# A change to a kernel

A Trainium2 kernel in raw Bass. Each change is traced through the code before it is run; then its result is given, and at the end why.

## The inputs

From the reference program:

~~~python
kernel_name = 'mk_conv_preact_d4_conv_nhwc384_d2d9ba'
~~~

The reference program's inputs, by name, type and shape:

~~~text
x: float32 [8, 8, 11, 384]
L0_conv_knowledge_mask: complex64 [8, 11, 384, 384]
L0_conv_polarization: float32 [8]
L0_conv_gauss_mean: float32 [8]
L0_conv_gauss_std: float32 [8]
L1_conv_knowledge_mask: complex64 [8, 11, 384, 384]
L1_conv_polarization: float32 [8]
L1_conv_gauss_mean: float32 [8]
L1_conv_gauss_std: float32 [8]
L2_conv_knowledge_mask: complex64 [8, 11, 384, 384]
L2_conv_polarization: float32 [8]
L2_conv_gauss_mean: float32 [8]
L2_conv_gauss_std: float32 [8]
L3_conv_knowledge_mask: complex64 [8, 11, 384, 384]
L3_conv_polarization: float32 [8]
L3_conv_gauss_mean: float32 [8]
L3_conv_gauss_std: float32 [8]
~~~

## The kernel

This version passes the check below. Parts that the changes do not touch are left out, as marked.

~~~python
import numpy as np
import concourse.bass as bass
import concourse.mybir as mybir
from contextlib import ExitStack
F32 = mybir.dt.float32
ALU = mybir.AluOpType
ACT = mybir.ActivationFunctionType
AX = mybir.AxisListType
B, N, C, S = 8, 8, 11, 384
LAYERS = 4
P = 128
BI = B * N
HALF = S // 2 + 1
REST = HALF - P
PAD = 2 * P
SCH = S // P
G, GE = 32, S // 32
TILES = N * C * LAYERS
RAW = 8
PIECE = 2
PIECES = -(-C // PIECE)
AHEAD = 5
SLOT = 256
TINY = 1e-17
GN_EPS = 1e-5
TWO_PI_HI = 6.28125
TWO_PI_LO = 2 * np.pi - 6.28125
ROUND = 12582912.0
COLS = {}
_at = 0
for _name, _n in (("ident", P), ("fold", P), ("samebatch", P), ("rows2", P), ("groupmean", BI),
                  ("batchof", P), ("nodeof", P), ("spread8", P), ("onehot", N), ("same", P), ("ones", P)):
    COLS[_name] = (_at, _n)
    _at += _n
NCONST = _at
def constants():
    t = np.zeros((P, NCONST), np.float32)
    def put(name, m):
        a = COLS[name][0]
        t[:m.shape[0], a:a + m.shape[1]] = m
# ... lines 41 to 46 left out
    put("rows2", np.tile(np.eye(BI), (1, 2)))
    put("groupmean", (b[:BI, None] == b[None, :BI]) / (N * C * GE))
    put("batchof", (b[:BI, None] == jb[None, :]) * 1.0)
    put("nodeof", ((b[:BI, None] == jb[None, :]) & (i[:BI, None] == jj[None, :])) * 1.0)
    put("spread8", (np.arange(N)[:, None] == i[None, :]) * 1.0)
    put("onehot", (i[:BI, None] == np.arange(N)[None, :]) * 1.0)
    put("same", ((jri[:, None] == ri[None, :]) & (jb[:, None] == b[None, :])) * 1.0)
    put("ones", np.ones((1, P)))
    s = np.arange(S)
    ang = 2 * np.pi * ((s[:, None] * s[None, :]) % S) / S
    dft = np.stack([np.cos(ang), -np.sin(ang)], 1).reshape(SCH, P, 2, S).transpose(1, 0, 2, 3)
    w = np.where((s == 0) | (s == S // 2), 1.0, 2.0)[:, None, None] / (S * N)
    inv = np.stack([np.cos(ang), -np.sin(ang)], 1) * w
    idft = np.zeros((P, 2, 2, S))
# ... lines 61 to 65 left out
def smear_layers(nc, x, masks, pols, means, stds, const_d, dft_d, idft_d, out):
    ctx = ExitStack()
    with ctx:
        def sb(name, *shape):
            return ctx.enter_context(nc.sbuf_tensor(name, list(shape), F32))
        def ps(name, *shape):
            return ctx.enter_context(nc.psum_tensor(name, list(shape), F32))
        def sem(name):
            return ctx.enter_context(nc.semaphore(name))
# ... lines 75 to 94 left out
        sig = sb("sig", P, SCH, 3 * BI)
        sigY = sb("sigY", P, 2, 3 * BI)
        signext = sb("signext", P, SCH, 3 * BI)
        xT = sb("xT", P, SCH, BI)
        xall = sb("xall", BI, C + 2, S)
        xn = sb("xn", P, S)
        scr = sb("scr", P, PIECE, S)
        gsum = sb("gsum", BI, C, G)
        gtmp = scr[0:BI, 0, 0:C * G].rearrange("p (c g) -> p c g", g=G)
        gtot = sb("gtot", P, G)
        vpart = sb("vpart", BI, PIECES, G)
        mean = sb("mean", BI, G)
        rstd = sb("rstd", BI, G)
        dc = sb("dc", BI, C)
# ... lines 109 to 118 left out
        dft = sb("dft", P, SCH, 2, S)
        idft = sb("idft", P, 2, 2, S)
        tiny2 = sb("tiny2", P, 1)
        gneps = sb("gneps", P, 1)
        pcol0 = sb("pcol0", N, 3, LAYERS)
        prow0 = sb("prow0", 1, 3, LAYERS, N)
        pcol = sb("pcol", P, 5, LAYERS)
        prow = sb("prow", P, 5, LAYERS, N)
        ptmp = sb("ptmp", P, 2, LAYERS * N)
        lcol = sb("lcol", P, 3)
        lrow = sb("lrow", P, 3, N)
        QT = ps("QT", P, SCH, 512)
        PA = ps("PA", P, 1024)
        PB = ps("PB", P, 1024)
        X = ps("X", P, 512)
        def con(name, rows):
            a, n = COLS[name]
            return cst[0:rows, a:a + n]
        ident = con("ident", P)
        SM = X[:, 0:HALF]
        TM = X[0:2 * B, SLOT:SLOT + HALF]
        raw_loaded = [sem(f"raw_loaded{k}") for k in range(RAW)]
        consts_loaded = sem("consts_loaded")
        memset_done = sem("memset_done")
        squares_ready = sem("squares_ready")
        qsum_ready = sem("qsum_ready")
        qT_ready = sem("qT_ready")
# ... lines 146 to 151 left out
        szT_ready = sem("szT_ready")
# ... lines 153 to 155 left out
        rT_ready = sem("rT_ready")
# ... lines 157 to 160 left out
        tmrow_ready = sem("tmrow_ready")
        acc_done = sem("acc_done")
        Et_re_ready = sem("Et_re_ready")
# ... lines 164 to 167 left out
        trig_in = sem("trig_in")
        trig_out = sem("trig_out")
        gtot_ready = sem("gtot_ready")
        mean_psum = sem("mean_psum")
        mean_ready = sem("mean_ready")
        centred = sem("centred")
        centred_sq = sem("centred_sq")
        vtot_ready = sem("vtot_ready")
        var_psum = sem("var_psum")
        rstd_ready = sem("rstd_ready")
# ... lines 178 to 188 left out
        sigY_ready = sem("sigY_ready")
# ... lines 190 to 194 left out
        Yt_ready = sem("Yt_ready")
# ... lines 196 to 199 left out
        dve_gate = sem("dve_gate")
        x_final = sem("x_final")
        stored = sem("stored")
        class Tally:
            def __init__(self, per_layer, per_c):
                self.per_layer, self.per_c, self.n, self.base = per_layer, per_c, 0, 0
            def layer(self, l):
                if isinstance(self.base, int):
                    self.start = self.base + self.n
                self.base, self.n = l * (self.per_layer + C * self.per_c) + self.start, 0
            def channel(self, c):
                assert self.n == self.per_layer, (self.n, self.per_layer)
                self.base, self.n = self.base + self.per_layer + c * self.per_c, 0
            def end(self):
                assert self.n == self.per_c, (self.n, self.per_c)
            def next(self):
                self.n += 1
                return self.base + (self.n - 1)
# ... lines 218 to 220 left out
        def past(n):
            return n + 1
        def wait(eng, s, value):
            if not isinstance(value, int) or value > 0:
                eng.wait_ge(s, value)
        def prologue(step):
            for g in range(-AHEAD, 0):
                step(0, g)
        block = ctx.enter_context(nc.Block())
        @block.sync
        def _(eng):
            def load(l, n, j, t):
                eng.dma_start(raw[:, j % RAW, :, :],
                              masks[l][j, n].rearrange("(m p) f -> p m f", p=P)).then_inc(raw_loaded[j % RAW], 16)
            for s in from_one:
                eng.sem_inc(s, 1)
            eng.sem_inc(szT_ready, 1)
            load(0, 0, 0, 0)
            eng.dma_start(cst[:, :], const_d).then_inc(consts_loaded, 16)
            eng.dma_start(xall[:, 1:C + 1, :], x.rearrange("b i c s -> (b i) c s")).then_inc(consts_loaded, 16)
            for j in range(1, 4):
                load(0, 0, j, j)
            for k, par in enumerate((pols, means, stds)):
                for l in range(LAYERS):
                    eng.dma_start(pcol0[:, k, l:l + 1], par[l].rearrange("(i o) -> i o", o=1)).then_inc(consts_loaded, 16)
                    eng.dma_start(prow0[:, k, l, :], par[l].rearrange("(o i) -> o i", o=1)).then_inc(consts_loaded, 16)
            eng.dma_start(dft[:, :, :, :].rearrange("p a b s -> p (a b s)"), dft_d).then_inc(consts_loaded, 16)
            eng.dma_start(idft[:, :, :, :].rearrange("p a b s -> p (a b s)"), idft_d).then_inc(consts_loaded, 16)
            for j in range(4, RAW):
                load(0, 0, j, j)
            def gather(it, j, finishes):
                eng.wait_ge(tmrow_ready, past((it - 1) * N + j + 1))
                if j == 0:
                    eng.sem_inc(load_gate, 1)
# ... lines 255 to 267 left out
            for j in range(N):
# ... lines 269 to 271 left out
                gather(LAYERS * C, j, LAYERS * C + LAYERS - 1)
            eng.wait_ge(x_final, past((C + 1) * LAYERS))
            eng.dma_start(out.rearrange("b i c s -> (b i) c s"), xall[:, 1:C + 1, :]).then_inc(stored, 16)
            eng.wait_ge(stored, 16)
            for j in range(AHEAD):
                eng.wait_ge(raw_loaded[j], 16 * (TILES // RAW + 1))
        N_CONST_LOADS = 4 + 2 * 3 * LAYERS
        @block.scalar
        def _(eng):
            eng.preload_act_table_set("natural_log_exp_and_others")
            eng.wait_ge(consts_loaded, 16 * N_CONST_LOADS)
            eng.wait_ge(memset_done, 1)
            eng.wait_ge(trig_in, 1)
            eng.activation(pcol[:, 3:5, :], ptmp[:, 0:2, 0:LAYERS], ACT.Sin).then_inc(trig_out, 1)
            eng.wait_ge(trig_in, 2)
            eng.activation(prow[:, 3:5, :, :].rearrange("p a l i -> p a (l i)"), ptmp[:, :, :],
                           ACT.Sin).then_inc(trig_out, 1)
            eng.preload_act_table_set("natural_log_exp_and_others")
            def take_squares(t, j):
                eng.wait_ge(raw_loaded[j % RAW], (t - (j % RAW)) * 2 + 16)
                wait(eng, qsum_ready, t)
                eng.activation(squares[:, :, :], raw[:, j % RAW, :, :], ACT.Square).then_inc(squares_ready, 1)
            def inverse_magnitude(t, j):
# ... lines 295 to 306 left out
            def rows_of_sz(t, j, c):
                eng.wait_ge(szb_ready, past(t + 1))
                eng.wait_ge(prod_ready, past(t))
                eng.activation(szrow[:, :, :], PA[:, 0:2 * HALF], ACT.Copy,
                               scale=mixcol[:, c, j:j + 1]).then_inc(szrow_ready, 1)
            def step(base, j, c=None):
                t = base + j
                if c is not None:
                    if j == 3:
                        fetch_x(c[1])
                    if j == 4:
                        fetch_sig(c[1], c[2])
                    rows_of_sz(t, j, c[0])
                if j + 2 >= 0:
                    exponentials(t + 2, j + 2)
                if j + 3 >= 0:
                    inverse_magnitude(t + 3, j + 3)
                take_squares(t + 5, j + 5)
            def fetch_x(f):
                eng.wait_ge(xT_psum, past(f + 1))
                eng.wait_ge(sig_psum, past(f))
                eng.activation(xT[:, :, :], PB[:, 0:S].rearrange("p (k r) -> p k r", r=P)[:, :, 0:BI],
                               ACT.Copy).then_inc(xT_ready, 1)
            def fetch_sig(f, copies):
                eng.wait_ge(sig_psum, past(f + 1))
                eng.wait_ge(sig_ready, past(copies))
                view = PB[:, 0:SCH * 2 * BI].rearrange("p (a b) -> p a b", a=SCH)
                eng.activation(signext[:, :, BI:3 * BI], view, ACT.Copy)
                eng.activation(signext[:, :, 0:BI], view[:, :, BI:2 * BI], ACT.Copy, scale=-1.0).then_inc(signext_ready, 1)
            prologue(step)
            with eng.Fori(0, LAYERS) as l:
                eng.wait_ge(mean_psum, l + 1)
                eng.activation(mean[:, :], PA[0:BI, 0:G], ACT.Copy).then_inc(mean_ready, 1)
                for k in range(PIECES):
                    n = min(PIECE, C - PIECE * k)
                    eng.wait_ge(centred, PIECES * l + k + 1)
                    eng.activation(scr[0:BI, 0:n, :], scr[0:BI, 0:n, :], ACT.Square).then_inc(centred_sq, 1)
                eng.wait_ge(var_psum, l + 1)
                eng.activation(rstd[:, :], PB[0:BI, 0:G], ACT.Ln, bias=gneps[0:BI, 0:1]).then_inc(act_done, 1)
                eng.wait_ge(act_done, 4 * l + 1)
                eng.activation(rstd[:, :], rstd[:, :], ACT.Exp, scale=-0.5).then_inc(rstd_ready, 1)
                eng.wait_ge(corr_ready, l + 1)
                eng.activation(mixcol[:, :, :], mixcol[:, :, :], ACT.Square).then_inc(act_done, 1)
                eng.activation(mixrow[:, :, :], mixrow[:, :, :], ACT.Square).then_inc(act_done, 1)
                eng.wait_ge(act_done, 4 * l + 3)
                eng.activation(mixcol[:, :, :], mixcol[:, :, :], ACT.Exp, scale=-0.5).then_inc(act_done, 1)
                eng.activation(mixrow[:, :, :], mixrow[:, :, :], ACT.Exp, scale=-0.5).then_inc(mix_exp, 1)
                fetch_x(l * (C + 1))
                fetch_sig(l * (C + 1), l * (C + 1))
                with eng.Fori(0, C) as c:
                    it = l * C + c
# ... lines 358 to 383 left out
            def step(base, j, f=None):
                t = base + j
                if f is not None and j > 0:
                    sum_over_j(t - 1, j - 1, f)
                if j + 4 >= 0:
                    sum_squares(t + 4, j + 4)
                if j + 2 >= 0:
                    weights(t + 2, j + 2)
# ... lines 392 to 408 left out
        def _(eng):
            def turn(out, in_):
                k = in_.shape[0]
                return eng.transpose(out, in_, cst[0:k, 0:k])
            eng.wait_ge(consts_loaded, 16 * N_CONST_LOADS)
            eng.matmul(PA[:, 0:3 * LAYERS], con("spread8", N), pcol0[:, :, :], start=True, stop=True)
            eng.matmul(PA[:, 64:64 + 3 * LAYERS * N], con("ones", 1), prow0[:, :, :, :],
                       start=True, stop=True).then_inc(params_ready, 1)
            def rows_of_sz(t):
                eng.wait_ge(szT_ready, t + 1)
                eng.wait_ge(Et_re_ready, t + 1)
                for u in range(2):
                    for k, n in ((0, P), (1, REST)):
                        last = turn(PA[:, u * HALF + k * P:u * HALF + k * P + n], szx[0:n, k, (1 - u) * BI:(3 - u) * BI])
                last.then_inc(szb_ready, 1)
# ... lines 424 to 437 left out
            def transpose_raw(t, j, ri):
                if ri == 0:
                    wait(eng, szrow_ready, t)
                else:
                    eng.wait_ge(En_ready, t + 1)
                bank = (PA, PB)[ri]
                v = raw[:, j % RAW, :, :].rearrange("p m (t r) -> p m t r", r=2)
# ... lines 445 to 448 left out
            def products_sm(t, j):
                eng.wait_ge(En_ready, t + 1)
                wait(eng, prod_ready, past(t))
                wait(eng, tmrow_ready, past(t))
                for m in range(SCH):
                    for ri in range(2):
                        eng.matmul(SM, sig[:, m, (1 - ri) * BI:(3 - ri) * BI], En[:, j % 2, ri, m, :],
                                   start=(m == 0 and ri == 0), stop=(m == SCH - 1 and ri == 1))
            def products_tm(t, j):
                eng.wait_ge(Et_ready, past(t + 1))
                for k in range(SCH):
                    for ri in range(2):
                        last = eng.matmul(TM, szT[:, j % 2, k, (1 - ri) * B:(3 - ri) * B], Et[:, j % 2, ri, k, :],
                                          start=(k == 0 and ri == 0), stop=(k == SCH - 1 and ri == 1))
                last.then_inc(smtm_ready, 1)
            PER_CHANNEL = (1, 2, 3, 4)
            def step(base, j, it=None, f=None):
                t = base + j
                if it is not None:
                    between(t, j, it, f)
                if it is not None:
                    if j == 0:
                        eng.wait_ge(sig_ready, past(f + 1))
                    rows_of_sz(t)
                    if j in PER_CHANNEL:
                        products_sm(t, j)
                    before_weights(j, it, f)
# ... lines 476 to 487 left out
            def fetch_x(f):
                eng.wait_ge(xn_ready, f + 1)
                for k in range(SCH):
                    last = turn(PB[:, k * P:(k + 1) * P], xn[:, k * P:(k + 1) * P])
                last.then_inc(xT_psum, 1)
            def fetch_sig(f):
                eng.wait_ge(xT_ready, f + 1)
                for m in range(SCH):
                    for ri in range(2):
                        for k in range(SCH):
                            last = eng.matmul(PB[:, (2 * m + ri) * BI:(2 * m + ri + 1) * BI], dft[:, k, ri, m * P:(m + 1) * P],
                                              xT[:, k, :], start=(k == 0), stop=(k == SCH - 1))
                last.then_inc(sig_psum, 1)
            def finish_smears(it):
                eng.wait_ge(mixB_ready, past(it))
                for slot in tm_gathered:
                    eng.wait_ge(slot, past(8 * N * it))
                for k in range(2):
                    last = eng.matmul(PB[:, k * P:(k + 1) * P], tmall[:, k * P:(k + 1) * P], mixB[:, :], start=True, stop=True)
                last.then_inc(t1_psum, 1)
                eng.wait_ge(acc_done, past(it * N))
                for k in range(2):
                    for ri in range(2):
                        a = 512 + k * P + ri * BI
                        last = eng.matmul(PB[:, a:a + BI], acc[:, ri, k * P:(k + 1) * P], con("fold", P)[:, ri * BI:(ri + 1) * BI],
                                          start=True, stop=True)
                last.then_inc(ya_psum, 1)
# ... lines 515 to 542 left out
                    eng.wait_ge(signext_ready, f + 2)
            eng.wait_ge(params_read, 1)
            prologue(step)
            with eng.Fori(0, LAYERS) as l:
                eng.wait_ge(gtot_ready, l + 1)
                eng.wait_ge(Et_re_ready, l * C * N + 1)
                eng.wait_ge(x_final, past(l * (C + 1)))
                eng.matmul(PA[0:BI, 0:G], con("groupmean", P), gtot[:, :], start=True, stop=True).then_inc(mean_psum, 1)
                eng.wait_ge(vtot_ready, l + 1)
                eng.wait_ge(Et_ready, past(l * C * N + 1))
                eng.matmul(PB[0:BI, 0:G], con("groupmean", P), gtot[:, :], start=True, stop=True).then_inc(var_psum, 1)
                eng.wait_ge(dchot_ready, l + 1)
                eng.matmul(PA[:, 0:C * N], con("samebatch", BI), dchot[:, :, :], start=True, stop=True)
                eng.matmul(PA[:, 96:96 + C], con("rows2", BI), dc[:, :], start=True, stop=True)
                eng.matmul(PA[:, 128:128 + C * N], con("batchof", BI), dchot[:, :, :], start=True, stop=True)
                eng.matmul(PA[:, 224:224 + C], con("nodeof", BI), dc[:, :], start=True, stop=True).then_inc(nb_psum, 1)
                fetch_x(l * (C + 1))
                fetch_sig(l * (C + 1))
                with eng.Fori(0, C) as c:
                    it = l * C + c
                    for j in range(N):
                        step(it * N, j, it, it + l)
                eng.wait_ge(Et_re_ready, (l + 1) * C * N + 1)
                eng.wait_ge(Et_ready, past((l + 1) * C * N + 1))
                finish_smears((l + 1) * C)
                finish_y(l * (C + 1) + C)
        @block.vector
        def _(eng):
            chain = Tally(per_layer=21, per_c=2 * N + 1)
            def then(ins):
                n = chain.next()
                ins.then_inc(dve_done, 1)
                eng.wait_ge(dve_done, n + 1)
            eng.memset(tiny2[:, :], TINY * TINY)
# ... lines 577 to 583 left out
            eng.memset(gneps[:, :], GN_EPS).then_inc(memset_done, 1)
            eng.wait_ge(memset_done, 1)
            eng.wait_ge(params_ready, 1)
            for k, (src, dst, n, w) in enumerate(((PA[:, 0:3 * LAYERS], pcol[:, 0:3, :], P, LAYERS),
                                                  (PA[:, 64:64 + 3 * LAYERS * N],
                                                   prow[:, 0:3, :, :], P, LAYERS * N))):
                v = dst.rearrange("p a l -> p (a l)") if k == 0 else dst.rearrange("p a l i -> p (a l i)")
                ins = eng.tensor_copy(v, src)
                then(ins)
                pol, std = v[:, 0:w], v[:, 2 * w:3 * w]
                r, turns = ptmp[0:n, 0, 0:w], ptmp[0:n, 1, 0:w]
                then(eng.reciprocal(std, std))
                then(eng.tensor_scalar(turns, pol, 1 / (2 * np.pi), ROUND, ALU.mult, ALU.add))
                then(eng.tensor_scalar(turns, turns, ROUND, None, ALU.subtract))
                then(eng.scalar_tensor_tensor(r, turns, -TWO_PI_HI, pol, ALU.mult, ALU.add))
                then(eng.scalar_tensor_tensor(r, turns, -TWO_PI_LO, r, ALU.mult, ALU.add))
                then(eng.tensor_scalar(r, r, 3.1415925, -3.1415925, ALU.min, ALU.max))
                then(eng.tensor_scalar(turns, r, -1.0, None, ALU.mult))
                then(eng.tensor_tensor(turns, turns, r, ALU.max))
                then(eng.tensor_scalar(turns, turns, -1.0, np.pi / 2, ALU.mult, ALU.add))
                eng.tensor_scalar(turns, turns, 1.0, None, ALU.mult).then_inc(trig_in, 1)
                eng.wait_ge(trig_out, k + 1)
            eng.tensor_copy(zinv[:, 0:1], tiny2[:, :]).then_inc(params_read, 1)
            def magnitudes(t, j):
                eng.wait_ge(rinv_ready, t + 1)
                wait(eng, w_ready, t - 1)
                eng.sem_inc(dve_gate, 1)
                for k in range(SCH):
                    last = eng.tensor_tensor_reduce(expT[:, j % 2, k, :], QT[:, k, 0:S], wT[:, j % 4, k, :], 1.0, 0.0,
                                                    ALU.mult, ALU.max, kmax[:, j % 4, k:k + 1])
                last.then_inc(kmax_done, 1)
                eng.wait_ge(kmax_done, t + 1)
                eng.tensor_scalar(negk[:, j % 4, :], kmax[:, j % 4, :], -1.0, None, ALU.mult).then_inc(negk_ready, 1)
            def scaled_signal(t, j, signal):
                eng.wait_ge(exp_ready, t + 1)
                eng.wait_ge(szb_ready, past(t))
                then(eng.reciprocal(zinv[:, :], zsum[:, j % 4, :]))
                v = signal[:, :, :].rearrange("p k (q i) -> p k q i", i=N)[:, :, :, j]
                then(eng.tensor_tensor(szT[:, j % 2, :, :], v, zinv[:, :].unsqueeze(2).to_broadcast([P, SCH, 3 * B]), ALU.mult))
                return eng.tensor_copy(szx[:, :, :].rearrange("p k (q i) -> p k q i", i=N),
                                       szT[:, j % 2, 0:2, :].unsqueeze(3).to_broadcast([P, 2, 3 * B, N]))
# ... lines 625 to 632 left out
            def mask_transposed(t, j, ri):
                eng.wait_ge(rT_ready, 2 * t + ri + 1)
                w = wT[:, j % 4, :, 0:HALF]
                if ri == 0:
                    eng.scalar_tensor_tensor(Et[:, j % 2, 0, :, :], view(PA), TINY, w, ALU.add, ALU.mult).then_inc(Et_re_ready, 1)
                else:
                    eng.tensor_tensor(Et[:, j % 2, 1, :, :], view(PB), w, ALU.mult).then_inc(Et_ready, 1)
# ... lines 640 to 664 left out
            def finish_x(f, row):
                eng.wait_ge(y_psum, past(f + 1))
                eng.wait_ge(x_kept, past(f))
                eng.tensor_tensor(xall[:, row, :], xall[:, row, :], PB[0:BI, 0:S], ALU.add).then_inc(x_final, 1)
            def take_signal(t, f, it=None):
                eng.wait_ge(signext_ready, f + 1)
                if it is not None:
                    scaled_signal(t, 0, signext).then_inc(szT_ready, 1)
                    eng.wait_ge(Yt_ready, past(f))
                    eng.sem_inc(dve_gate, 1)
                    eng.tensor_copy(sigY[:, :, :], sig[:, 0:2, :]).then_inc(sigY_ready, 1)
                    eng.wait_ge(sigY_ready, past(it + 1))
                else:
                    then(scaled_signal(t, 0, signext))
                eng.tensor_copy(sig[:, :, :], signext[:, :, :]).then_inc(sig_ready, 1)
            def fetch(f, c):
                wait(eng, xT_psum, past(f))
                def gv(a):
                    return a.rearrange("p (g e) -> p g e", e=GE)
                def gb(a):
                    return a.unsqueeze(2).to_broadcast([BI, G, GE])
                then(eng.tensor_tensor(gv(xn[0:BI, :]), gv(xall[:, c + 1, :]), gb(mean[:, :]), ALU.subtract))
                eng.tensor_tensor(gv(xn[0:BI, :]), gv(xn[0:BI, :]), gb(rstd[:, :]), ALU.mult).then_inc(xn_ready, 1)
                eng.wait_ge(xn_ready, f + 1)
                eng.scalar_tensor_tensor(xall[:, c + 1, :], xn[0:BI, :], keep[:, :].unsqueeze(2)[:, c, :], xall[:, c + 1, :],
                                         ALU.mult, ALU.add).then_inc(x_kept, 1)
            def step(base, j, it=None, f=None, row=None):
                t = base + j
                if it is not None:
                    if j > 0:
                        products(t - 1, j - 1)
                    if j == 1:
                        finish_smears(f, it)
                    if j == 2:
                        fetch(f + 1, row + 1)
                        finish_x(f, row)
                if j + 2 >= 0:
                    magnitudes(t + 2, j + 2)
                if j + 1 >= 0:
                    mask_natural(t + 1, j + 1)
                    mask_transposed(t + 1, j + 1, 0)
                    mask_transposed(t + 1, j + 1, 1)
                if it is not None and j < N - 1:
                    if j == 0:
                        eng.wait_ge(sig_ready, past(f + 1))
                    scaled_signal(t + 1, j + 1, sig).then_inc(szT_ready, 1)
                if j == N - 1:
                    take_signal(t + 1, f + 1, it)
            eng.wait_ge(consts_loaded, 16 * N_CONST_LOADS)
            prologue(step)
            with eng.Fori(0, LAYERS) as l:
                chain.layer(l)
                xg = xall[:, 1:C + 1, :].rearrange("p c (g e) -> p c g e", e=GE)
                then(eng.tensor_reduce(gsum[:, :, :], xg, AX.X, ALU.add))
                eng.tensor_reduce(gtot[0:BI, :], gsum[:, :, :].rearrange("p c g -> p g c"), AX.X, ALU.add).then_inc(gtot_ready, 1)
                eng.wait_ge(mean_ready, l + 1)
                for k in range(PIECES):
                    n = min(PIECE, C - PIECE * k)
                    v = scr[0:BI, 0:n, :].rearrange("p c (g e) -> p c g e", e=GE)
                    eng.tensor_tensor(v, xg[:, PIECE * k:PIECE * k + n, :, :],
                                      mean[:, :].unsqueeze(1).unsqueeze(3).to_broadcast([BI, n, G, GE]),
                                      ALU.subtract).then_inc(centred, 1)
                    eng.wait_ge(centred_sq, PIECES * l + k + 1)
                    then(eng.tensor_reduce(vpart[:, k, :], v.rearrange("p c g e -> p g c e"), AX.XY, ALU.add))
                eng.tensor_reduce(gtot[0:BI, :], vpart[:, :, :].rearrange("p k g -> p g k"), AX.X, ALU.add).then_inc(vtot_ready, 1)
                eng.wait_ge(rstd_ready, l + 1)
                then(eng.scalar_tensor_tensor(gtmp[:, :, :], mean[:, :].unsqueeze(1).to_broadcast([BI, C, G]), -float(GE),
                                              gsum[:, :, :], ALU.mult, ALU.add))
                then(eng.tensor_tensor(gtmp[:, :, :], gtmp[:, :, :], rstd[:, :].unsqueeze(1).to_broadcast([BI, C, G]), ALU.mult))
                then(eng.tensor_reduce(dc[:, :], gtmp[:, :, :], AX.X, ALU.add))
                eng.tensor_tensor(dchot[:, :, :], dc[:, :].unsqueeze(2).to_broadcast([BI, C, N]),
                                  con("onehot", BI).unsqueeze(1).to_broadcast([BI, C, N]), ALU.mult).then_inc(dchot_ready, 1)
                eng.tensor_copy(lcol[:, 0:2], pcol[:, 1:3, l])
                eng.tensor_copy(lcol[:, 2:3], pcol[:, 4:5, l])
# ... lines 739 to 751 left out
                def row(k):
                    return lrow[:, k, :].unsqueeze(1).to_broadcast([P, C, N])
# ... lines 754 to 759 left out
                eng.tensor_scalar(mixcol[:, :, :], mixcol[:, :, :], lcol[:, 2:3], None, ALU.mult)
                eng.tensor_tensor(mr, mr, row(2), ALU.mult).then_inc(mix_ready, 1)
                eng.wait_ge(mix_ready, l + 1)
                fetch(l * (C + 1), 0)
                take_signal(l * C * N, l * (C + 1))
                with eng.Fori(0, C) as c:
                    it = l * C + c
                    chain.channel(c)
                    f = it + l
                    for j in range(N):
                        step(it * N, j, it, f, c)
                    products(it * N + N - 1, N - 1)
                    chain.end()
                f = l * (C + 1) + C
                finish_smears(f, (l + 1) * C)
                finish_x(f, C)
                eng.wait_ge(x_final, past(f + 1))
_PARAMS = ("knowledge_mask", "polarization", "gauss_mean", "gauss_std")
def kernel(**inputs):
    import concourse.bacc as _bacc
    from concourse.bass_utils import run_bass_kernel_spmd as _run
    nc = _bacc.Bacc("TRN2", target_bir_lowering=False, num_devices=1)
    arrays = {}
    def give(name, a):
        arrays[name] = np.ascontiguousarray(a)
        return nc.dram_tensor(name, arrays[name].shape, F32, kind="ExternalInput").ap()
    x = give("x", inputs["x"])
    par = {k: [] for k in _PARAMS}
# ... lines 788 to 794 left out
    out = nc.dram_tensor("out", (B, N, C, S), F32, kind="ExternalOutput").ap()
# ... lines 796 to 799 left out
~~~

## The check

Each version is built for the chip and then run in the instruction-level simulator with its race detector on. The run must end, and the outputs must be finite and agree with the reference within bounds. A version can fail by a data race, a semaphore race, a deadlock, NaN or inf, wrong values, a read of memory that it has not written, or a refusal by the build. The simulator fills memory that was never written with NaN and refuses most reads of bytes that still belong to an earlier tile. The race detector takes semaphore waits and drains, with what follows from them, as order. Queue order serves between TensorE's matmuls and transposes, except in the row-tile case below; on another engine it does not order a compute instruction's write after an earlier compute instruction's read, whatever the distance. It also counts as data races, when nothing orders them, two engines on one PSUM bank and 32-partition quadrant, reads included; two matmuls from different row tiles of one tiling mode into one bank and quadrant; and two Pool instructions in which different Q7 cores both read or both write the same 16 partitions, the cores being counted from each operand's start partition. A wait on an engine's compute instruction covers its earlier compute instructions. Most reads of SBUF or PSUM bytes last written under another tensor's name are refused, padding included.

## Change 1, to the kernel above

~~~diff
--- before.py
+++ after.py
@@ -18,7 +18,6 @@
 TILES = N * C * LAYERS
 RAW = 8
 PIECE = 2
-PIECES = -(-C // PIECE)
 AHEAD = 5
 SLOT = 256
 TINY = 1e-17
@@ -29,7 +28,7 @@
 COLS = {}
 _at = 0
 for _name, _n in (("ident", P), ("fold", P), ("samebatch", P), ("rows2", P), ("groupmean", BI),
-                  ("batchof", P), ("nodeof", P), ("spread8", P), ("onehot", N), ("same", P), ("ones", P)):
+                  ("batchof", P), ("nodeof", P), ("onehot", N), ("same", P), ("ones", P)):
     COLS[_name] = (_at, _n)
     _at += _n
 NCONST = _at
@@ -48,8 +47,7 @@
     put("groupmean", (b[:BI, None] == b[None, :BI]) / (N * C * GE))
     put("batchof", (b[:BI, None] == jb[None, :]) * 1.0)
     put("nodeof", ((b[:BI, None] == jb[None, :]) & (i[:BI, None] == jj[None, :])) * 1.0)
-    put("spread8", (np.arange(N)[:, None] == i[None, :]) * 1.0)
-    put("onehot", (i[:BI, None] == np.arange(N)[None, :]) * 1.0)
+    put("onehot", (i[:, None] == np.arange(N)[None, :]) * 1.0)
     put("same", ((jri[:, None] == ri[None, :]) & (jb[:, None] == b[None, :])) * 1.0)
     put("ones", np.ones((1, P)))
     s = np.arange(S)
@@ -99,10 +97,11 @@
         xall = sb("xall", BI, C + 2, S)
         xn = sb("xn", P, S)
         scr = sb("scr", P, PIECE, S)
-        gsum = sb("gsum", BI, C, G)
+        gsum = sb("gsum", BI, C + 1, G)
         gtmp = scr[0:BI, 0, 0:C * G].rearrange("p (c g) -> p c g", g=G)
         gtot = sb("gtot", P, G)
-        vpart = sb("vpart", BI, PIECES, G)
+        m2 = sb("m2", BI, C + 1, G)
+        dev2 = scr[0:BI, 1, 0:C * G].rearrange("p (c g) -> p c g", g=G)
         mean = sb("mean", BI, G)
         rstd = sb("rstd", BI, G)
         dc = sb("dc", BI, C)
@@ -120,7 +119,6 @@
         idft = sb("idft", P, 2, 2, S)
         tiny2 = sb("tiny2", P, 1)
         gneps = sb("gneps", P, 1)
-        pcol0 = sb("pcol0", N, 3, LAYERS)
         prow0 = sb("prow0", 1, 3, LAYERS, N)
         pcol = sb("pcol", P, 5, LAYERS)
         prow = sb("prow", P, 5, LAYERS, N)
@@ -136,9 +134,10 @@
             return cst[0:rows, a:a + n]
         ident = con("ident", P)
         SM = X[:, 0:HALF]
-        TM = X[0:2 * B, SLOT:SLOT + HALF]
+        TM = PA[0:2 * B, SCH * SLOT:SCH * SLOT + HALF]
         raw_loaded = [sem(f"raw_loaded{k}") for k in range(RAW)]
         consts_loaded = sem("consts_loaded")
+        tables_loaded = sem("tables_loaded")
         memset_done = sem("memset_done")
         squares_ready = sem("squares_ready")
         qsum_ready = sem("qsum_ready")
@@ -170,8 +169,6 @@
         gtot_ready = sem("gtot_ready")
         mean_psum = sem("mean_psum")
         mean_ready = sem("mean_ready")
-        centred = sem("centred")
-        centred_sq = sem("centred_sq")
         vtot_ready = sem("vtot_ready")
         var_psum = sem("var_psum")
         rstd_ready = sem("rstd_ready")
@@ -201,17 +198,20 @@
         x_final = sem("x_final")
         stored = sem("stored")
         class Tally:
-            def __init__(self, per_layer, per_c):
-                self.per_layer, self.per_c, self.n, self.base = per_layer, per_c, 0, 0
+            def __init__(self, before, per_c, after):
+                self.before, self.per_c, self.after, self.n, self.base = before, per_c, after, 0, 0
             def layer(self, l):
-                if isinstance(self.base, int):
-                    self.start = self.base + self.n
-                self.base, self.n = l * (self.per_layer + C * self.per_c) + self.start, 0
+                self.start = self.n
+                self.base = self.first = l * (self.before + C * self.per_c + self.after) + self.start
+                self.n = 0
             def channel(self, c):
-                assert self.n == self.per_layer, (self.n, self.per_layer)
-                self.base, self.n = self.base + self.per_layer + c * self.per_c, 0
+                assert self.n == self.before, (self.n, self.before)
+                self.base, self.n = self.first + self.before + c * self.per_c, 0
+            def last_channel_done(self):
+                assert self.n == self.per_c, (self.n, self.per_c)
+                self.base, self.n = self.first + self.before + C * self.per_c, 0
             def end(self):
-                assert self.n == self.per_c, (self.n, self.per_c)
+                assert self.n == self.after, (self.n, self.after)
             def next(self):
                 self.n += 1
                 return self.base + (self.n - 1)
@@ -234,18 +234,16 @@
                               masks[l][j, n].rearrange("(m p) f -> p m f", p=P)).then_inc(raw_loaded[j % RAW], 16)
             for s in from_one:
                 eng.sem_inc(s, 1)
-            eng.sem_inc(szT_ready, 1)
             load(0, 0, 0, 0)
             eng.dma_start(cst[:, :], const_d).then_inc(consts_loaded, 16)
+            for k, par in enumerate((pols, means, stds)):
+                for l in range(LAYERS):
+                    eng.dma_start(prow0[:, k, l, :], par[l].rearrange("(o i) -> o i", o=1)).then_inc(consts_loaded, 16)
             eng.dma_start(xall[:, 1:C + 1, :], x.rearrange("b i c s -> (b i) c s")).then_inc(consts_loaded, 16)
             for j in range(1, 4):
                 load(0, 0, j, j)
-            for k, par in enumerate((pols, means, stds)):
-                for l in range(LAYERS):
-                    eng.dma_start(pcol0[:, k, l:l + 1], par[l].rearrange("(i o) -> i o", o=1)).then_inc(consts_loaded, 16)
-                    eng.dma_start(prow0[:, k, l, :], par[l].rearrange("(o i) -> o i", o=1)).then_inc(consts_loaded, 16)
-            eng.dma_start(dft[:, :, :, :].rearrange("p a b s -> p (a b s)"), dft_d).then_inc(consts_loaded, 16)
-            eng.dma_start(idft[:, :, :, :].rearrange("p a b s -> p (a b s)"), idft_d).then_inc(consts_loaded, 16)
+            eng.dma_start(dft[:, :, :, :].rearrange("p a b s -> p (a b s)"), dft_d).then_inc(tables_loaded, 16)
+            eng.dma_start(idft[:, :, :, :].rearrange("p a b s -> p (a b s)"), idft_d).then_inc(tables_loaded, 16)
             for j in range(4, RAW):
                 load(0, 0, j, j)
             def gather(it, j, finishes):
@@ -275,15 +273,13 @@
             eng.wait_ge(stored, 16)
             for j in range(AHEAD):
                 eng.wait_ge(raw_loaded[j], 16 * (TILES // RAW + 1))
-        N_CONST_LOADS = 4 + 2 * 3 * LAYERS
+        N_CONST_LOADS = 2 + 3 * LAYERS
         @block.scalar
         def _(eng):
             eng.preload_act_table_set("natural_log_exp_and_others")
             eng.wait_ge(consts_loaded, 16 * N_CONST_LOADS)
             eng.wait_ge(memset_done, 1)
             eng.wait_ge(trig_in, 1)
-            eng.activation(pcol[:, 3:5, :], ptmp[:, 0:2, 0:LAYERS], ACT.Sin).then_inc(trig_out, 1)
-            eng.wait_ge(trig_in, 2)
             eng.activation(prow[:, 3:5, :, :].rearrange("p a l i -> p a (l i)"), ptmp[:, :, :],
                            ACT.Sin).then_inc(trig_out, 1)
             eng.preload_act_table_set("natural_log_exp_and_others")
@@ -337,21 +333,17 @@
             with eng.Fori(0, LAYERS) as l:
                 eng.wait_ge(mean_psum, l + 1)
                 eng.activation(mean[:, :], PA[0:BI, 0:G], ACT.Copy).then_inc(mean_ready, 1)
-                for k in range(PIECES):
-                    n = min(PIECE, C - PIECE * k)
-                    eng.wait_ge(centred, PIECES * l + k + 1)
-                    eng.activation(scr[0:BI, 0:n, :], scr[0:BI, 0:n, :], ACT.Square).then_inc(centred_sq, 1)
                 eng.wait_ge(var_psum, l + 1)
                 eng.activation(rstd[:, :], PB[0:BI, 0:G], ACT.Ln, bias=gneps[0:BI, 0:1]).then_inc(act_done, 1)
                 eng.wait_ge(act_done, 4 * l + 1)
                 eng.activation(rstd[:, :], rstd[:, :], ACT.Exp, scale=-0.5).then_inc(rstd_ready, 1)
+                fetch_x(l * (C + 1))
                 eng.wait_ge(corr_ready, l + 1)
                 eng.activation(mixcol[:, :, :], mixcol[:, :, :], ACT.Square).then_inc(act_done, 1)
                 eng.activation(mixrow[:, :, :], mixrow[:, :, :], ACT.Square).then_inc(act_done, 1)
                 eng.wait_ge(act_done, 4 * l + 3)
                 eng.activation(mixcol[:, :, :], mixcol[:, :, :], ACT.Exp, scale=-0.5).then_inc(act_done, 1)
                 eng.activation(mixrow[:, :, :], mixrow[:, :, :], ACT.Exp, scale=-0.5).then_inc(mix_exp, 1)
-                fetch_x(l * (C + 1))
                 fetch_sig(l * (C + 1), l * (C + 1))
                 with eng.Fori(0, C) as c:
                     it = l * C + c
@@ -411,11 +403,10 @@
                 k = in_.shape[0]
                 return eng.transpose(out, in_, cst[0:k, 0:k])
             eng.wait_ge(consts_loaded, 16 * N_CONST_LOADS)
-            eng.matmul(PA[:, 0:3 * LAYERS], con("spread8", N), pcol0[:, :, :], start=True, stop=True)
-            eng.matmul(PA[:, 64:64 + 3 * LAYERS * N], con("ones", 1), prow0[:, :, :, :],
+            eng.matmul(PA[:, 0:3 * LAYERS * N], con("ones", 1), prow0[:, :, :, :],
                        start=True, stop=True).then_inc(params_ready, 1)
-            def rows_of_sz(t):
-                eng.wait_ge(szT_ready, t + 1)
+            def rows_of_sz(t, l):
+                eng.wait_ge(szT_ready, t + l + 1)
                 eng.wait_ge(Et_re_ready, t + 1)
                 for u in range(2):
                     for k, n in ((0, P), (1, REST)):
@@ -438,6 +429,7 @@
             def transpose_raw(t, j, ri):
                 if ri == 0:
                     wait(eng, szrow_ready, t)
+                    wait(eng, tmrow_ready, past(t - 1))
                 else:
                     eng.wait_ge(En_ready, t + 1)
                 bank = (PA, PB)[ri]
@@ -449,12 +441,12 @@
             def products_sm(t, j):
                 eng.wait_ge(En_ready, t + 1)
                 wait(eng, prod_ready, past(t))
-                wait(eng, tmrow_ready, past(t))
                 for m in range(SCH):
                     for ri in range(2):
                         eng.matmul(SM, sig[:, m, (1 - ri) * BI:(3 - ri) * BI], En[:, j % 2, ri, m, :],
                                    start=(m == 0 and ri == 0), stop=(m == SCH - 1 and ri == 1))
             def products_tm(t, j):
+                eng.wait_ge(Et_re_ready, t + 2)
                 eng.wait_ge(Et_ready, past(t + 1))
                 for k in range(SCH):
                     for ri in range(2):
@@ -462,14 +454,14 @@
                                           start=(k == 0 and ri == 0), stop=(k == SCH - 1 and ri == 1))
                 last.then_inc(smtm_ready, 1)
             PER_CHANNEL = (1, 2, 3, 4)
-            def step(base, j, it=None, f=None):
+            def step(base, j, it=None, f=None, l=None):
                 t = base + j
                 if it is not None:
                     between(t, j, it, f)
                 if it is not None:
+                    rows_of_sz(t, l)
                     if j == 0:
                         eng.wait_ge(sig_ready, past(f + 1))
-                    rows_of_sz(t)
                     if j in PER_CHANNEL:
                         products_sm(t, j)
                     before_weights(j, it, f)
@@ -543,6 +535,7 @@
                     eng.wait_ge(signext_ready, f + 2)
             eng.wait_ge(params_read, 1)
             prologue(step)
+            eng.wait_ge(tables_loaded, 2 * 16)
             with eng.Fori(0, LAYERS) as l:
                 eng.wait_ge(gtot_ready, l + 1)
                 eng.wait_ge(Et_re_ready, l * C * N + 1)
@@ -551,24 +544,24 @@
                 eng.wait_ge(vtot_ready, l + 1)
                 eng.wait_ge(Et_ready, past(l * C * N + 1))
                 eng.matmul(PB[0:BI, 0:G], con("groupmean", P), gtot[:, :], start=True, stop=True).then_inc(var_psum, 1)
+                fetch_x(l * (C + 1))
                 eng.wait_ge(dchot_ready, l + 1)
                 eng.matmul(PA[:, 0:C * N], con("samebatch", BI), dchot[:, :, :], start=True, stop=True)
                 eng.matmul(PA[:, 96:96 + C], con("rows2", BI), dc[:, :], start=True, stop=True)
                 eng.matmul(PA[:, 128:128 + C * N], con("batchof", BI), dchot[:, :, :], start=True, stop=True)
                 eng.matmul(PA[:, 224:224 + C], con("nodeof", BI), dc[:, :], start=True, stop=True).then_inc(nb_psum, 1)
-                fetch_x(l * (C + 1))
                 fetch_sig(l * (C + 1))
                 with eng.Fori(0, C) as c:
                     it = l * C + c
                     for j in range(N):
-                        step(it * N, j, it, it + l)
+                        step(it * N, j, it, it + l, l)
                 eng.wait_ge(Et_re_ready, (l + 1) * C * N + 1)
                 eng.wait_ge(Et_ready, past((l + 1) * C * N + 1))
                 finish_smears((l + 1) * C)
                 finish_y(l * (C + 1) + C)
         @block.vector
         def _(eng):
-            chain = Tally(per_layer=21, per_c=2 * N + 1)
+            chain = Tally(before=15, per_c=2 * N + 5, after=4)
             def then(ins):
                 n = chain.next()
                 ins.then_inc(dve_done, 1)
@@ -584,25 +577,25 @@
             eng.memset(gneps[:, :], GN_EPS).then_inc(memset_done, 1)
             eng.wait_ge(memset_done, 1)
             eng.wait_ge(params_ready, 1)
-            for k, (src, dst, n, w) in enumerate(((PA[:, 0:3 * LAYERS], pcol[:, 0:3, :], P, LAYERS),
-                                                  (PA[:, 64:64 + 3 * LAYERS * N],
-                                                   prow[:, 0:3, :, :], P, LAYERS * N))):
-                v = dst.rearrange("p a l -> p (a l)") if k == 0 else dst.rearrange("p a l i -> p (a l i)")
-                ins = eng.tensor_copy(v, src)
-                then(ins)
-                pol, std = v[:, 0:w], v[:, 2 * w:3 * w]
-                r, turns = ptmp[0:n, 0, 0:w], ptmp[0:n, 1, 0:w]
-                then(eng.reciprocal(std, std))
-                then(eng.tensor_scalar(turns, pol, 1 / (2 * np.pi), ROUND, ALU.mult, ALU.add))
-                then(eng.tensor_scalar(turns, turns, ROUND, None, ALU.subtract))
-                then(eng.scalar_tensor_tensor(r, turns, -TWO_PI_HI, pol, ALU.mult, ALU.add))
-                then(eng.scalar_tensor_tensor(r, turns, -TWO_PI_LO, r, ALU.mult, ALU.add))
-                then(eng.tensor_scalar(r, r, 3.1415925, -3.1415925, ALU.min, ALU.max))
-                then(eng.tensor_scalar(turns, r, -1.0, None, ALU.mult))
-                then(eng.tensor_tensor(turns, turns, r, ALU.max))
-                then(eng.tensor_scalar(turns, turns, -1.0, np.pi / 2, ALU.mult, ALU.add))
-                eng.tensor_scalar(turns, turns, 1.0, None, ALU.mult).then_inc(trig_in, 1)
-                eng.wait_ge(trig_out, k + 1)
+            v, w = prow[:, 0:3, :, :].rearrange("p a l i -> p (a l i)"), LAYERS * N
+            then(eng.tensor_copy(v, PA[:, 0:3 * w]))
+            pol, std = v[:, 0:w], v[:, 2 * w:3 * w]
+            r, turns = ptmp[:, 0, :], ptmp[:, 1, :]
+            then(eng.reciprocal(std, std))
+            then(eng.tensor_scalar(turns, pol, 1 / (2 * np.pi), ROUND, ALU.mult, ALU.add))
+            then(eng.tensor_scalar(turns, turns, ROUND, None, ALU.subtract))
+            then(eng.scalar_tensor_tensor(r, turns, -TWO_PI_HI, pol, ALU.mult, ALU.add))
+            then(eng.scalar_tensor_tensor(r, turns, -TWO_PI_LO, r, ALU.mult, ALU.add))
+            then(eng.tensor_scalar(r, r, 3.1415925, -3.1415925, ALU.min, ALU.max))
+            then(eng.tensor_scalar(turns, r, -1.0, None, ALU.mult))
+            then(eng.tensor_tensor(turns, turns, r, ALU.max))
+            then(eng.tensor_scalar(turns, turns, -1.0, np.pi / 2, ALU.mult, ALU.add))
+            eng.tensor_scalar(turns, turns, 1.0, None, ALU.mult).then_inc(trig_in, 1)
+            eng.wait_ge(trig_out, 1)
+            own = scr[:, 0, 0:5 * w].rearrange("p (a i) -> p a i", i=N)
+            then(eng.tensor_tensor(own, prow[:, :, :, :].rearrange("p a l i -> p (a l) i"),
+                                   con("onehot", P).unsqueeze(1).to_broadcast([P, 5 * LAYERS, N]), ALU.mult))
+            then(eng.tensor_reduce(pcol[:, :, :].rearrange("p a l -> p (a l)"), own, AX.X, ALU.add))
             eng.tensor_copy(zinv[:, 0:1], tiny2[:, :]).then_inc(params_read, 1)
             def magnitudes(t, j):
                 eng.wait_ge(rinv_ready, t + 1)
@@ -668,16 +661,22 @@
                 eng.tensor_tensor(xall[:, row, :], xall[:, row, :], PB[0:BI, 0:S], ALU.add).then_inc(x_final, 1)
             def take_signal(t, f, it=None):
                 eng.wait_ge(signext_ready, f + 1)
+                scaled_signal(t, 0, signext).then_inc(szT_ready, 1)
                 if it is not None:
-                    scaled_signal(t, 0, signext).then_inc(szT_ready, 1)
-                    eng.wait_ge(Yt_ready, past(f))
-                    eng.sem_inc(dve_gate, 1)
-                    eng.tensor_copy(sigY[:, :, :], sig[:, 0:2, :]).then_inc(sigY_ready, 1)
                     eng.wait_ge(sigY_ready, past(it + 1))
-                else:
-                    then(scaled_signal(t, 0, signext))
                 eng.tensor_copy(sig[:, :, :], signext[:, :, :]).then_inc(sig_ready, 1)
-            def fetch(f, c):
+            def statistics(row, n=1):
+                def of(buffer):
+                    return buffer[:, row:row + n, :] if isinstance(row, int) else buffer[:, row, :].unsqueeze(1)
+                def split(a):
+                    return a.rearrange("p c (g e) -> p c g e", e=GE)
+                v = split(scr[0:BI, 0:n, :])
+                then(eng.tensor_reduce(of(gsum), split(of(xall)), AX.X, ALU.add))
+                then(eng.scalar_tensor_tensor(v, of(gsum).unsqueeze(3).to_broadcast([BI, n, G, GE]), -1.0 / GE,
+                                              split(of(xall)), ALU.mult, ALU.add))
+                then(eng.tensor_tensor(v, v, v, ALU.mult))
+                then(eng.tensor_reduce(of(m2), v, AX.X, ALU.add))
+            def normalise(f, c):
                 wait(eng, xT_psum, past(f))
                 def gv(a):
                     return a.rearrange("p (g e) -> p g e", e=GE)
@@ -686,6 +685,7 @@
                 then(eng.tensor_tensor(gv(xn[0:BI, :]), gv(xall[:, c + 1, :]), gb(mean[:, :]), ALU.subtract))
                 eng.tensor_tensor(gv(xn[0:BI, :]), gv(xn[0:BI, :]), gb(rstd[:, :]), ALU.mult).then_inc(xn_ready, 1)
                 eng.wait_ge(xn_ready, f + 1)
+            def keep_x(c):
                 eng.scalar_tensor_tensor(xall[:, c + 1, :], xn[0:BI, :], keep[:, :].unsqueeze(2)[:, c, :], xall[:, c + 1, :],
                                          ALU.mult, ALU.add).then_inc(x_kept, 1)
             def step(base, j, it=None, f=None, row=None):
@@ -696,13 +696,22 @@
                     if j == 1:
                         finish_smears(f, it)
                     if j == 2:
-                        fetch(f + 1, row + 1)
+                        normalise(f + 1, row + 1)
+                        keep_x(row + 1)
                         finish_x(f, row)
                 if j + 2 >= 0:
                     magnitudes(t + 2, j + 2)
+                if it is not None and j == 4:
+                    eng.wait_ge(x_final, past(f + 1))
+                    eng.sem_inc(dve_gate, 1)
+                    statistics(row)
                 if j + 1 >= 0:
                     mask_natural(t + 1, j + 1)
                     mask_transposed(t + 1, j + 1, 0)
+                    if j == N - 1:
+                        eng.wait_ge(Yt_ready, past(f + 1))
+                        eng.sem_inc(dve_gate, 1)
+                        eng.tensor_copy(sigY[:, :, :], sig[:, 0:2, :]).then_inc(sigY_ready, 1)
                     mask_transposed(t + 1, j + 1, 1)
                 if it is not None and j < N - 1:
                     if j == 0:
@@ -710,26 +719,21 @@
                     scaled_signal(t + 1, j + 1, sig).then_inc(szT_ready, 1)
                 if j == N - 1:
                     take_signal(t + 1, f + 1, it)
-            eng.wait_ge(consts_loaded, 16 * N_CONST_LOADS)
+            for c in range(0, C, PIECE):
+                statistics(c + 1, min(PIECE, C - c))
             prologue(step)
             with eng.Fori(0, LAYERS) as l:
                 chain.layer(l)
-                xg = xall[:, 1:C + 1, :].rearrange("p c (g e) -> p c g e", e=GE)
-                then(eng.tensor_reduce(gsum[:, :, :], xg, AX.X, ALU.add))
-                eng.tensor_reduce(gtot[0:BI, :], gsum[:, :, :].rearrange("p c g -> p g c"), AX.X, ALU.add).then_inc(gtot_ready, 1)
+                eng.tensor_reduce(gtot[0:BI, :], gsum[:, 1:C + 1, :].rearrange("p c g -> p g c"),
+                                  AX.X, ALU.add).then_inc(gtot_ready, 1)
                 eng.wait_ge(mean_ready, l + 1)
-                for k in range(PIECES):
-                    n = min(PIECE, C - PIECE * k)
-                    v = scr[0:BI, 0:n, :].rearrange("p c (g e) -> p c g e", e=GE)
-                    eng.tensor_tensor(v, xg[:, PIECE * k:PIECE * k + n, :, :],
-                                      mean[:, :].unsqueeze(1).unsqueeze(3).to_broadcast([BI, n, G, GE]),
-                                      ALU.subtract).then_inc(centred, 1)
-                    eng.wait_ge(centred_sq, PIECES * l + k + 1)
-                    then(eng.tensor_reduce(vpart[:, k, :], v.rearrange("p c g e -> p g c e"), AX.XY, ALU.add))
-                eng.tensor_reduce(gtot[0:BI, :], vpart[:, :, :].rearrange("p k g -> p g k"), AX.X, ALU.add).then_inc(vtot_ready, 1)
+                then(eng.scalar_tensor_tensor(gtmp[:, :, :], mean[:, :].unsqueeze(1).to_broadcast([BI, C, G]), -float(GE),
+                                              gsum[:, 1:C + 1, :], ALU.mult, ALU.add))
+                then(eng.scalar_tensor_tensor(dev2, gtmp[:, :, :], 1.0 / GE, gtmp[:, :, :], ALU.mult, ALU.mult))
+                then(eng.tensor_tensor(dev2, dev2, m2[:, 1:C + 1, :], ALU.add))
+                eng.tensor_reduce(gtot[0:BI, :], dev2.rearrange("p c g -> p g c"), AX.X, ALU.add).then_inc(vtot_ready, 1)
                 eng.wait_ge(rstd_ready, l + 1)
-                then(eng.scalar_tensor_tensor(gtmp[:, :, :], mean[:, :].unsqueeze(1).to_broadcast([BI, C, G]), -float(GE),
-                                              gsum[:, :, :], ALU.mult, ALU.add))
+                normalise(l * (C + 1), 0)
                 then(eng.tensor_tensor(gtmp[:, :, :], gtmp[:, :, :], rstd[:, :].unsqueeze(1).to_broadcast([BI, C, G]), ALU.mult))
                 then(eng.tensor_reduce(dc[:, :], gtmp[:, :, :], AX.X, ALU.add))
                 eng.tensor_tensor(dchot[:, :, :], dc[:, :].unsqueeze(2).to_broadcast([BI, C, N]),
@@ -760,7 +764,7 @@
                 eng.tensor_scalar(mixcol[:, :, :], mixcol[:, :, :], lcol[:, 2:3], None, ALU.mult)
                 eng.tensor_tensor(mr, mr, row(2), ALU.mult).then_inc(mix_ready, 1)
                 eng.wait_ge(mix_ready, l + 1)
-                fetch(l * (C + 1), 0)
+                keep_x(0)
                 take_signal(l * C * N, l * (C + 1))
                 with eng.Fori(0, C) as c:
                     it = l * C + c
@@ -769,11 +773,14 @@
                     for j in range(N):
                         step(it * N, j, it, f, c)
                     products(it * N + N - 1, N - 1)
-                    chain.end()
+                chain.last_channel_done()
                 f = l * (C + 1) + C
                 finish_smears(f, (l + 1) * C)
                 finish_x(f, C)
                 eng.wait_ge(x_final, past(f + 1))
+                eng.sem_inc(dve_gate, 1)
+                statistics(C)
+                chain.end()
 _PARAMS = ("knowledge_mask", "polarization", "gauss_mean", "gauss_std")
 def kernel(**inputs):
     import concourse.bacc as _bacc
~~~

### Trace

1. Hunks in order.
- `PIECES` and the `spread8` table go; `onehot` takes 128 rows.
- `gsum` grows to C+1 rows, `m2` replaces `vpart`, and `dev2` aliases `scr` row 1. `pcol0` goes.
- `TM` moves from bank X to `PA[0:16, 768:961]`.
- `tables_loaded` is added; `centred` and `centred_sq` go.
- `Tally` gets a part after the channels.
- Sync drops its `szT_ready` increment and the pcol0 loads, and `N_CONST_LOADS` changes.
- Scalar: one Sin, no centred loop, `fetch_x` earlier.
- Tensor: one params matmul, `szT_ready` at `t + l + 1`, `tmrow_ready` moved to `transpose_raw`, a new `Et_re_ready, t + 2`, a tables wait, `fetch_x` earlier.
- Vector: pcol from prow, `statistics`, `normalise`/`keep_x` split, `sigY` copy earlier, variance from m2.

2. Loads. `consts_loaded` receives cst, x and 3*4 prow0 loads, 14 in all; `2 + 3 * LAYERS` is 14. Each wait asks for the full 224, so no partial count is relied on. `tables_loaded` gets two DMAs and tensor waits for 32 before the layer loop. The printed readers of dft come after it; idft's use is left out, in finish_y presumably, so nothing is claimed there.

3. Vector lost its own `consts_loaded` wait. Does `statistics` read xall before the DMA lands? Vector passes `wait_ge(params_ready, 1)`, raised by a matmul issued after tensor's wait for 224. This orders xall and cst before vector. Closed.

4. Parameters. The matmul fills PA columns 0:96, one bank; the copy takes 96. `ptmp` rows are 32 wide. Scalar writes `prow[:, 3:5]` after `trig_in` 1, and vector waits for `trig_out` 1. `own` is 5*32 = 160 columns of 384. The product with onehot keeps i(p), the same selection spread8 made; `i` has 128 entries since the old spread8 used `i[None, :]` in a P-wide table. `pcol` gets all 20 columns through a `then`. Closed.

5. dve_done counts. Old 21 = gsum 1 + pieces 6 + gtmp, mult, dc 3 + fetch 1 + take_signal 3 + left-out 7. New: gtmp, dev2, dev2 add 3 + normalise 1 + mult, dc 2 + left-out 7 + scaled_signal 2 = 15, as `before=15`. Per channel: 8*2 + 1 + 4 = 21 = `2*N+5`. After: 4. The layer base steps by 15 + 231 + 4 = 250, and `last_channel_done` sets first + 15 + 231. The start is the count before the loop, since base is then 0. The counts agree for l = 0, 1 and 3.

6. szT_ready without its starting 1. Layer 0: the initial `take_signal` gives 1, and t=0 waits for 1. Channel 0: j=0..6 give 2..8 and j=7 gives 9, so t=8 waits for 9. Layer 0 ends at 89; the next initial take gives 90, and t=88, l=1 waits for 88+1+1 = 90. Last layer, t=351, l=3: 355, and the increments before it are 3*89 + 88 = 355. Closed.

7. Is the second szx write at a layer boundary safe? Both writes wait for `szb_ready, past(t)`, and tensor reads szx only after the later increment of step 6. Intervening `then` waits finish the earlier vector copy that reads szT. Closed.

8. TM in PA bank 1 (columns 512..1023), quadrant 0, with the third raw slot. Writers there: transposes and TM, both TensorE. Reader of the transposes: `mask_transposed(.., 0)`. From the layer wait `Et_re_ready, l*C*N + 1`, this semaphore starts at 0, so `t + 2` means tile t+1's PA read is over. `products_tm(t)` thus writes after vector left the bank. The next PA transposes, for tile t+2, wait for `tmrow_ready, past(t+1)`: TM of tile t has been read. For t+1 the wait is past(t), TM(t-1). Tile 0 gives past(-1) = 0, no wait, and nothing is pending.

9. Can two readers meet in that bank? Vector's mask for t+2 needs rT_ready of t+2, after those transposes, after tmrow(t). `rows_of_sz` writes columns 0:386, bank 0, and szrow reads bank 0. The layer matmuls on PA end at column 235. A start on TM clears written-bits in bank 1, but the Trainium skill's PSUM page makes that matter only to another accumulating group; transposes accumulate nothing. Use of PA by the left-out finish_y is not visible.

10. SM now has X without TM, so dropping `tmrow_ready` from `products_sm` is matched; SM is still held by `prod_ready, past(t)`.

11. Does `Et_re_ready, t + 2` deadlock? Vector does mask(t+1, 0) in step t before `products(t)`. At j=7 of the last channel it still masks tile (l+1)*C*N, as the layer-end wait already expects. Tensor's call order is in left-out lines of `step`; `transpose_raw(t+1)` needs szrow of t, which follows `rows_of_sz(t)`. No printed line makes a cycle.

12. sigY earlier at j=7. It waits for `Yt_ready, past(f+1)`, as the old call did with f+1. At j=2 `finish_x(f)` has already waited for `y_psum, past(f+1)`, the later stage of the same Y, so no new dependence on mask(t+1, 1) appears. `sigY_ready` is waited for before sig is overwritten, and rT_ready for ri=1 is waited for in between.

13. Statistics. At j=4 of channel c, `finish_x` has written row c and x_final reaches past(f+1) = f+2; the wait closes that read-after-write. Rows 0..10 come in the loop and 11 afterwards, so rows 1..11 are fresh when `gtot` is formed. Initially pairs from c=0 to 10, the last with n=1, cover rows 1..11. Row 0 is the dummy already fed by finish_x; its initial fill is left out.

14. Formula: m2 = sum (x - gsum/12)^2, and dev2 = (gsum - 12 mean)^2/12 + m2, the group's sum about the mean. groupmean divides by N*C*GE. Correct. gtmp and dev2 each use 352 of 384 columns, and gtmp survives to the rstd product because `normalise` writes only xn.

15. Operands of the statistics and variance steps: at most three free dims as written, starts at partition 0, all SBUF. `gsum.unsqueeze(3)` broadcasts [64,n,32,12]. Vector's in-place steps each have a `then` or a semaphore wait before the next reader. Closed.

16. Earlier fetch_x. Tensor writes PB after `xn_ready`, which follows rstd_ready and hence Scalar's Ln read of PB. Scalar's fetch_x needs only that transpose, so it cannot block corr_ready. `keep_x(0)` reads xn, unchanged until j=2; x_kept counts are unchanged. `act_done` still gives 4 per layer.

17. rows_of_sz before sig_ready at j=0: it reads szx, guarded by szT_ready; the layer's PA readers on vector precede that increment. Sig readers remain after the wait as far as printed.

18. Space: gsum +128 B, m2 over vpart +768, spread8 −512, pcol0 −48: +336 B a partition, small.

19. Weighing: no printed fault. The riskiest new access is TM beside the transposes in PA bank 1, closed by `eng.wait_ge(Et_re_ready, t + 2)` and `wait(eng, tmrow_ready, past(t - 1))`. The residual risk lies in left-out users of PA, scr and szT_ready. The forecast is a pass.

Verdict before the run: it passes the check (chance of passing: 82 in 100).

### Result

The version passed the check.

## Why change 1 passed

A near version failed with a data race:

~~~text
PsumBankConflict: PSUM bank conflict (core 0): DVE READ(PA) and the earlier PE WRITE(PA) both use PSUM bank 4, partitions 0-31, and nothing orders them: the earlier instruction is PE instruction #113 and engine DVE is only synchronized with PE instructions through #95.
Prior Instruction I-1266 :  PE Matmult out=[dt.float32@PA_set+768:[[1024, 16], [1, 193]]] in=[dt.float32@Et_set+193:[[2316, 128], [1, 193]], dt.float32@szT_set+32:[[144, 128], [1, 16]]] start_tensor_calc=False stop_tensor_calc=False tile_size=(128, 32) tile_position=(0, 0) 
[cut]
~~~

From that version to this one:

~~~diff
--- before.py
+++ after.py
@@ -447,4 +447,5 @@
                                    start=(m == 0 and ri == 0), stop=(m == SCH - 1 and ri == 1))
             def products_tm(t, j):
+                eng.wait_ge(Et_re_ready, t + 2)
                 eng.wait_ge(Et_ready, past(t + 1))
                 for k in range(SCH):
@@ -454,10 +455,10 @@
                 last.then_inc(smtm_ready, 1)
             PER_CHANNEL = (1, 2, 3, 4)
-            def step(base, j, it=None, f=None):
+            def step(base, j, it=None, f=None, l=None):
                 t = base + j
                 if it is not None:
                     between(t, j, it, f)
                 if it is not None:
-                    rows_of_sz(t, f - it)
+                    rows_of_sz(t, l)
                     if j == 0:
                         eng.wait_ge(sig_ready, past(f + 1))
@@ -554,5 +555,5 @@
                     it = l * C + c
                     for j in range(N):
-                        step(it * N, j, it, it + l)
+                        step(it * N, j, it, it + l, l)
                 eng.wait_ge(Et_re_ready, (l + 1) * C * N + 1)
                 eng.wait_ge(Et_ready, past((l + 1) * C * N + 1))
~~~

The riskiest move put `TM` at `PA[0:2 * B, SCH * SLOT:SCH * SLOT + HALF]`, columns 768 to 960. That is PA's second bank, which vector also reads in `mask_transposed(.., 0)`. Before the change TM lay in `X`, so no mask read met it.

The near version's `products_tm(t)` waited for `Et_ready, past(t + 1)`. That orders it behind both masks of tile t, but not behind the PA mask of tile t+1. The message names that matmul: output `PA_set+768`, PSUM bank 4, with a DVE read of PA known only through PE #95 while the matmul is #113. Its operands, `Et_set+193` and `szT_set+32`, are k=1, ri=0 in slot 0. The DVE read is not printed; it is likely `mask_transposed(t + 1, .., 0)`.

`eng.wait_ge(Et_re_ready, t + 2)` places TM after that read. The replacement of `f - it` by `l` gives the same value.

Before tile t+2's transposes reuse the bank, `wait(eng, tmrow_ready, past(t - 1))` in `transpose_raw` asks for TM of tile t to be done.

The deciding rule, that two engines on one PSUM bank and 32-partition quadrant must be ordered, reads included, is in the check and the message; the Trainium skill's PSUM page reports the same as a hardware error.

The trace in hindsight. The forecast was right. Step 8 decided it: it named the t+2 wait and the tile t+1 read that it closes, and step 19 ranked it as the main risk.

Step 16 is false in "Scalar's fetch_x needs only that transpose". It also runs `eng.wait_ge(sig_psum, past(f))`, a count of f+1. Tensor's preceding `fetch_sig` supplies that count, or at f = 0 the semaphore's starting increment that `past` allows for, so the conclusion stands.

Recounted and correct: dve_done 15, 21, 4 and 250 a layer; szT_ready 90 and 355; 336 B.

Step 12's "the later stage of the same Y" and step 11's queue order rested on left-out lines, as did the doubts about idft and about other users of PA and scr. The pass settles these for the simulator only.

To carry over. When a PSUM tile moves into a bank that another engine reads, check the new writer against that engine's read for the next iteration's tile as well as the current one, by bank and quadrant, even if the columns are disjoint.
